# A change to a kernel

A Trainium2 kernel in Tile for eight cores. Each change is traced through the code before it is run; then its result is given, and at the end why.

## The inputs

From the reference program:

~~~python
kernel_name = 'mk_decoder_preln_d1_seqx_r2_706232'
~~~

The reference program's inputs, by name, type and shape, before any split over the cores:

~~~text
x: bfloat16 [1, 4096, 512]
ctx_1024: bfloat16 [1, 3202, 512]
L0_attn_qk_w: bfloat16 [512, 1024]
L0_attn_qk_b: bfloat16 [1024]
L0_attn_lepe_w: bfloat16 [3, 512, 512]
L0_attn_lepe_b: bfloat16 [512]
L0_xattn_Wk: bfloat16 [512, 512]
L0_xattn_Wv: bfloat16 [512, 512]
L0_xattn_bv: bfloat16 [512]
L0_xattn_Wq: bfloat16 [512, 512]
L0_xattn_bq: bfloat16 [512]
L0_xattn_Wo: bfloat16 [512, 512]
L0_xattn_bo: bfloat16 [512]
L0_ffn_w1: bfloat16 [2048, 512]
L0_ffn_b1: bfloat16 [2048]
L0_ffn_w2: bfloat16 [512, 2048]
L0_ffn_b2: bfloat16 [512]
~~~

## The kernel

This version passes the check below.

~~~python
import numpy as np
import concourse.bass as bass
import concourse.tile as tile
from concourse import mybir
from concourse.libnrt import PhysicalAddress, get_dma_mask_from_physical, logical_to_physical_core_id
BF = mybir.dt.bfloat16
I32 = mybir.dt.int32
F32 = mybir.dt.float32
AF = mybir.ActivationFunctionType
OP = mybir.AluOpType
AX = mybir.AxisListType
W8 = ("core_a", "core_b", "hbm")
N, D, H, KC = 4096, 512, 2048, 3202
R = N // 8
KT = 25
def input_shard_spec():
    return {
        "x": (None, W8, None),
        "L0_ffn_w1": (W8, None),
        "L0_ffn_w2": (W8, None),
        "L0_xattn_Wk": (None, W8),
        "L0_xattn_Wo": (W8, None),
    }
def _bf(a):
    import ml_dtypes
    return np.ascontiguousarray(a).astype(ml_dtypes.bfloat16)
def _tables():
    j = np.arange(256, dtype=np.float64)
    theta = (1.0 / np.float32(10000.0) ** (j.astype(np.float32) / np.float32(256))).astype(np.float32)
    ang = (np.arange(N, dtype=np.float32)[:, None] * theta[None, :]).astype(np.float64)
    cs = np.stack([np.cos(ang), np.sin(ang)], 0)
    rk = cs.reshape(2, 8, 4, 128, 256).transpose(1, 3, 0, 2, 4)
    rq = cs.reshape(2, 8, 512, 2, 128).transpose(1, 4, 0, 3, 2)
    return _bf(rk.reshape(8, 128, 2048)), _bf(rq.reshape(8, 128, 2048))
def kernel(tc, ins, outs):
    nc = tc.nc
    out = outs[0][:]
    ins = {k: v[:] for k, v in ins.items()}
    x = ins["x"][0]
    ctx = ins["ctx_1024"][0]
    qk_w, qk_b = ins["L0_attn_qk_w"], ins["L0_attn_qk_b"]
    lepe_w, lepe_b = ins["L0_attn_lepe_w"], ins["L0_attn_lepe_b"]
    Wk, Wv, bv = ins["L0_xattn_Wk"], ins["L0_xattn_Wv"], ins["L0_xattn_bv"]
    Wq, bq = ins["L0_xattn_Wq"], ins["L0_xattn_bq"]
    Wo, bo = ins["L0_xattn_Wo"], ins["L0_xattn_bo"]
    w1, b1, w2, b2 = (ins["L0_ffn_" + k] for k in ("w1", "b1", "w2", "b2"))
    rk_np, rq_np = _tables()
    rk_d = nc.inline_tensor(rk_np, name="rope_rows")
    rq_d = nc.inline_tensor(rq_np, name="rope_cols")
    id_d = nc.inline_tensor(_bf(np.eye(128)), name="ident_bf")
    hm = np.zeros((8, 128, 2, 8), np.float32)
    for r in range(8):
        for s_, q in enumerate((r - 1, r + 1)):
            if 0 <= q < 8:
                hm[r, :, s_, q] = 1.0
    hm_d = nc.inline_tensor(_bf(hm.reshape(8, 128, 16)), name="halo_mask")
    hs = np.zeros((128, 4, 8), np.float32)
    for p in range(128):
        for tl in range(4):
            hs[p, tl, (tl % 2) * 4 + p // 32] = 1.0 / N
    hs_d = nc.inline_tensor(hs.reshape(128, 32), name="head_sel")
    GR = [list(range(8))]
    GELU = "gelu_and_others"
    import contextlib
    with contextlib.ExitStack() as es:
        sb = es.enter_context(tc.sbuf_pool(name="sb", bufs=1))
        wk = es.enter_context(tc.sbuf_pool(name="wk", bufs=2))
        ps = es.enter_context(tc.psum_pool(name="ps", bufs=1))
        def T(shape, dt, name, **kw):
            return sb.tile(shape, dt, name=name, tag=kw.pop("tag", name), **kw)
        def P(shape, dt, tag, bufs):
            return ps.tile(shape, dt, name=tag, tag=tag, bufs=bufs)
        pid = nc.sync.partition_id()
        xt = T([128, 4, D], BF, "xt")
        ident = T([128, 128], BF, "ident")
        nc.scalar.preload_act_table_set("natural_log_exp_and_others")
        kbr = T([128, D], BF, "kbr")
        qkw = T([128, 4, 1024], BF, "qkw")
        def load_k(eng, c):
            eng.dma_start(out=qkw[:, c:c + 2, 512:1024],
                          in_=qk_w[c * 128:c * 128 + 256, 512:1024].rearrange("(c p) n -> p c n", p=128))
        def load_x(t):
            nc.sync.dma_start(out=xt[:, t, :], in_=x[t * 128:t * 128 + 128, :])
        for t in range(4):
            load_x(t)
        nc.scalar.dma_start(out=ident[:], in_=id_d[:, :])
        nc.gpsimd.dma_start(out=kbr[0:128:32, :], in_=qk_b[512:1024].unsqueeze(0).to_broadcast([4, D]))
        load_k(nc.scalar, 0)
        load_k(nc.scalar, 2)
        vec = T([28, 128], BF, "vec")
        for e in range(2):
            nc.sync.dma_start(
                out=vec[24 + 2 * e:26 + 2 * e, :],
                in_=qk_b[0:512].rearrange("(t p e) -> e t p", p=128, e=2)[e])
        rk = T([128, 2, 4, 256], BF, "rk")
        rq = T([128, 2, 2, 512], BF, "rq")
        nc.sync.dma_start(out=rk[:].rearrange("p a t j -> p (a t j)"), in_=rk_d[bass.ds(pid, 1), :, :].rearrange("o p f -> (o p) f"))
        nc.sync.dma_start(out=qkw[:, :, 0:512], in_=qk_w[:, 0:512].rearrange("(c p) n -> p c n", p=128))
        nc.gpsimd.dma_start(out=vec[0:16, :], in_=b1.rearrange("(t p) -> t p", p=128))
        nc.gpsimd.dma_start(out=vec[16:20, :], in_=bq.rearrange("(t p) -> t p", p=128))
        nc.gpsimd.dma_start(out=vec[20:24, :], in_=bv.rearrange("(t p) -> t p", p=128))
        lbB = T([128, D], BF, "lbB")
        nc.sync.dma_start(out=lbB[:], in_=lepe_b.unsqueeze(0).to_broadcast([128, D]))
        Wq_s = T([128, 4, D], BF, "Wq_s")
        Wv_s = T([128, 4, D], BF, "Wv_s")
        nc.sync.dma_start(out=Wq_s[:], in_=Wq.rearrange("(c p) n -> p c n", p=128))
        Wk_s = T([128, 4, 64], BF, "Wk_s")
        nc.sync.dma_start(out=Wk_s[:], in_=Wk.rearrange("(c p) n -> p c n", p=128))
        Wo_s = T([64, D], BF, "Wo_s")
        nc.sync.dma_start(out=Wo_s[:], in_=Wo[:, :])
        nc.sync.dma_start(out=Wv_s[:], in_=Wv.rearrange("(c p) n -> p c n", p=128))
        csh = T([100, 4, D], BF, "csh")
        nc.sync.dma_start(out=csh[:], in_=ctx[bass.ds(pid * 400, 400), :].rearrange("(j p) d -> p j d", p=100))
        lw = T([128, 3, 4, D], BF, "lw")
        for i in (1, 2, 0):
            nc.sync.dma_start(out=lw[:, i], in_=lepe_w[i].rearrange("(c p) n -> p c n", p=128))
            if i == 1:
                nc.sync.dma_start(out=rq[:].rearrange("p a t n -> p (a t n)"),
                                  in_=rq_d[bass.ds(pid, 1), :, :].rearrange("o p f -> (o p) f"))
        hmask = T([128, 2, 8], BF, "hmask")
        nc.sync.dma_start(out=hmask[:].rearrange("p s r -> p (s r)"), in_=hm_d[bass.ds(pid, 1), :, :].rearrange("o p f -> (o p) f"))
        hsel = T([128, 4, 8], F32, "hsel")
        nc.sync.dma_start(out=hsel[:].rearrange("p a b -> p (a b)"), in_=hs_d[:, :])
        ctNt = T([98, D], BF, "ctNt")
        for g in range(4):
            nc.sync.dma_start(out=ctNt[32 * g:32 * g + 2, :], in_=ctx[3200:3202, :])
        w1_s = T([128, 2, D], BF, "w1_s")
        w2_s = T([64, H], BF, "w2_s")
        eps = T([128, 1], F32, "eps")
        nc.vector.memset(eps[:], 1e-5)
        mhalf = T([128, 1], F32, "mhalf")
        nc.vector.memset(mhalf[:], -0.5)
        mone = T([128, 1], F32, "mone")
        nc.vector.memset(mone[:], -1.0)
        ones_b = T([128, 128], BF, "ones_b")
        nc.vector.memset(ones_b[:], 1.0)
        shA = T([128, 258], BF, "shA")
        shL = T([128, 2], F32, "shL")
        shM = T([128, 4, 64], BF, "shM")
        gM = T([128, 4, 512], BF, "gM")
        gA = T([128, 8, 258], BF, "gA")
        gL = T([128, 8, 2], F32, "gL")
        shKV = T([128, 268], BF, "shKV")
        gKV = T([128, 8, 268], BF, "gKV")
        shB = T([128, 4, 400], BF, "shB")
        gB = T([128, 4, 3200], BF, "gB")
        shC = T([128, 4, 256], BF, "shC")
        gC = T([128, 8, 4, 256], BF, "gC")
        shD = T([128, 16, 64], BF, "shD")
        def gather(cc, dst, src, sem, pat):
            inc = cc.remote_dma_broadcast_einops(dst[:], src[:], remote_sem=sem, repeat=pat)
            cc.wait_inc(sem, inc, acquire=[dst[:]])
        def ln_stats(src, np_, nm, pool=False):
            st = wk.tile([np_, 6], F32, name=nm + "st", tag="st", bufs=4)
            nc.vector.bn_stats(out=st[:], in_=src)
            mv = wk.tile([np_, 2], F32, name=nm + "mv", tag="mv", bufs=4)
            nc.vector.bn_aggr(out=mv[:], in_=st[:])
            rs = wk.tile([np_, 1], F32, name=nm + "rs", tag="rs", bufs=4)
            lg = wk.tile([np_, 1], F32, name=nm + "lg", tag="lg", bufs=4)
            if pool:
                nc.gpsimd.tensor_add(out=lg[:], in0=mv[:, 1:2], in1=eps[0:np_, :])
                nc.gpsimd.tensor_tensor(out=rs[:], in0=lg[:], in1=mhalf[0:np_, :], op=OP.pow)
            else:
                nc.scalar.activation(out=lg[:], in_=mv[:, 1:2], func=AF.Ln, bias=eps[0:np_, :])
                nc.scalar.activation(out=rs[:], in_=lg[:], func=AF.Exp, scale=-0.5)
            return mv, rs
        def layer_norm(src, dst, np_, nm, pool=False):
            mv, rs = ln_stats(src, np_, nm, pool)
            nc.vector.tensor_scalar(out=dst, in0=src, scalar1=mv[:, 0:1], scalar2=rs[:, 0:1],
                                    op0=OP.subtract, op1=OP.mult)
        es.enter_context(tc.manual_schedule(engines={mybir.EngineType.PE, mybir.EngineType.DVE, mybir.EngineType.Activation,
                                                      mybir.EngineType.Pool}))
        first = contextlib.ExitStack()
        cc = first.enter_context(tc.collective(replica_groups=GR, shared_outs=[t[:] for t in (gM, gA, gKV, gB)], sems=4))
        sM, sA, sKV, sB = cc.sems
        xn = T([128, 4, D], BF, "xn")
        xnT = T([128, 4, 514], BF, "xnT")
        kk = T([128, 4, 2, 256], BF, "kk")
        scr = T([128, 12, 4, 256], BF, "scr", tag="ctN")
        ra = scr[:, 0:4]
        ek, rk_, eq, rq_ = (scr[:, 4 + 2 * i:6 + 2 * i].rearrange("p a b j -> p (a b j)").rearrange("p (t n) -> p t n", t=4)
                            for i in range(4))
        krp = T([128, 4, 512], BF, "krp")
        pw = P([128, D], F32, "s", 2)
        def spin(n):
            for _ in range(n):
                nc.tensor.matmul(pw[:], lhsT=ones_b[:], rhs=ones_b[:, 0:1].to_broadcast([128, D]), start=True, stop=True)
        spin(9)
        pks = [P([128, D], F32, "acc", 4) for _ in range(4)]
        def kbias(t):
            nc.tensor.matmul(pks[t][:], lhsT=ones_b[32 * t:32 * t + 1, :], rhs=kbr[32 * t:32 * t + 1, :], start=True, stop=False)
        sts, mvs1, rss = {}, {}, {}
        def bn(key, src, np_):
            sts[key] = wk.tile([np_, 6], F32, name="ln1st", tag="st", bufs=4)
            nc.vector.bn_stats(out=sts[key][:], in_=src)
        def aggr(key, np_):
            mvs1[key] = wk.tile([np_, 2], F32, name="ln1mv", tag="mv", bufs=4)
            nc.vector.bn_aggr(out=mvs1[key][:], in_=sts[key][:])
        def rstd(key, np_):
            rss[key] = wk.tile([np_, 1], F32, name="ln1rs", tag="rs", bufs=4)
            lg = wk.tile([np_, 1], F32, name="ln1lg", tag="lg", bufs=4)
            nc.scalar.activation(out=lg[:], in_=mvs1[key][:, 1:2], func=AF.Ln, bias=eps[0:np_, :])
            nc.scalar.activation(out=rss[key][:], in_=lg[:], func=AF.Exp, scale=-0.5)
        def norm(t):
            nc.vector.tensor_scalar(out=xn[:, t, :], in0=xt[:, t, :], scalar1=mvs1[t][:, 0:1], scalar2=rss[t][:],
                                    op0=OP.subtract, op1=OP.mult)
        def x_tp(t):
            tp = P([128, 4, 128], BF, "t", 2)
            for c in range(4):
                nc.tensor.transpose(tp[:, c, :], xn[:, t, c * 128:(c + 1) * 128], ident[:])
            nc.scalar.copy(out=xnT[:, :, 1 + t * 128:1 + t * 128 + 128], in_=tp[:])
        kes = {}
        def kmm(t, c0=0, c1=4):
            for c in range(c0, c1):
                nc.tensor.matmul(pks[t][:], lhsT=xnT[:, c, 1 + t * 128:129 + t * 128], rhs=qkw[:, c, 512:1024],
                                 start=False, stop=(c == 3))
        def kexp(t):
            pke = pks[t][:].rearrange("p (j e) -> p e j", e=2)
            kes[t] = tuple(v[:, t].rearrange("p (e j) -> p e j", e=2) for v in (ek, rk_))
            nc.scalar.activation(out=kes[t][0], in_=pke, func=AF.Exp)
        def krelu(t):
            nc.scalar.activation(out=kes[t][1], in_=pks[t][:].rearrange("p (j e) -> p e j", e=2), func=AF.Relu)
        def kmin(t):
            nc.vector.tensor_scalar(out=kes[t][0], in0=kes[t][0], scalar1=1.0, scalar2=None, op0=OP.min)
        def kadd(t):
            nc.vector.tensor_add(out=kk[:, t, :, :], in0=kes[t][1], in1=kes[t][0])
        def rp(i, ts, eng):
            a, b = ((0, 0), (1, 1), (0, 1), (1, 0))[i]
            eng.tensor_mul(out=ra[:, i, ts], in0=kk[:, ts, a, :], in1=rk[:, b, ts, :])
        def rp_sub(ts):
            nc.vector.tensor_sub(out=krp[:, ts, 0:256], in0=ra[:, 0, ts], in1=ra[:, 1, ts])
        def rp_add(ts):
            nc.vector.tensor_add(out=krp[:, ts, 256:512], in0=ra[:, 2, ts], in1=ra[:, 3, ts])
        V, G = nc.vector, nc.gpsimd
        TS = [slice(t, t + 1) for t in range(4)]
        def rps(t):
            rp(1, TS[t], G)
            rp(0, TS[t], V)
            rp(3, TS[t], V)
            rp(2, TS[t], G if t < 3 else V)
        def rpa(t):
            rp_sub(TS[t])
            rp_add(TS[t])
        vecT = T([128, 28], F32, "vecT")
        vecTb = T([128, 28], BF, "vecTb")
        bn(0, xt[:, 0, :], 128)
        aggr(0, 128)
        rstd(0, 128)
        bn(1, xt[:, 1, :], 128)
        aggr(1, 128)
        rstd(1, 128)
        norm(0)
        x_tp(0)
        for t in range(4):
            kbias(t)
        norm(1)
        x_tp(1)
        kmm(0)
        bn(2, xt[:, 2, :], 128)
        aggr(2, 128)
        rstd(2, 128)
        bn(3, xt[:, 3, :], 128)
        aggr(3, 128)
        rstd(3, 128)
        norm(2)
        kexp(0)
        kmm(1, 0, 2)
        x_tp(2)
        kmm(1, 2, 4)
        norm(3)
        krelu(0)
        x_tp(3)
        nc.gpsimd.tensor_copy(out=shKV[:, 260:264], in_=xnT[:, :, 512])
        nc.gpsimd.tensor_copy(out=shKV[:, 264:268], in_=xnT[:, :, 1])
        kexp(1)
        krelu(1)
        kmm(2)
        tp = P([128, 28], BF, "t", 2)
        nc.tensor.transpose(tp[:], vec[:], ident[0:28, 0:28])
        kmm(3)
        kmin(0)
        kadd(0)
        kexp(2)
        krelu(2)
        kmin(1)
        rps(0)
        kadd(1)
        kexp(3)
        krelu(3)
        nc.vector.tensor_copy(out=vecT[:], in_=tp[:])
        nc.vector.tensor_copy(out=vecTb[:], in_=tp[:])
        rpa(0)
        kmin(2)
        rps(1)
        kadd(2)
        rpa(1)
        kmin(3)
        rps(2)
        kadd(3)
        rpa(2)
        rps(3)
        rpa(3)
        qT = T([128, 2, 2, R], BF, "qT")
        pqs = {}
        def qmm(bi):
            e, tl = divmod(bi, 2)
            pqs[bi] = P([128, R], F32, "acc", 4)
            for c in range(4):
                w = qkw[:, c, tl * 256:tl * 256 + 256].rearrange("p (j e) -> p e j", e=2)[:, e, :]
                nc.tensor.matmul(pqs[bi][:], lhsT=w, rhs=xnT[:, c, 1:513], start=(c == 0), stop=(c == 3))
        def qexp(bi):
            qe, qr = eq[:, bi], rq_[:, bi]
            nc.scalar.activation(out=qe, in_=pqs[bi][:], func=AF.Exp, bias=vecT[:, 24 + bi:25 + bi])
            nc.scalar.activation(out=qr, in_=pqs[bi][:], func=AF.Relu, bias=vecT[:, 24 + bi:25 + bi])
        def qsum(bi):
            e, tl = divmod(bi, 2)
            qe, qr = eq[:, bi], rq_[:, bi]
            nc.vector.tensor_scalar(out=qe, in0=qe, scalar1=1.0, scalar2=None, op0=OP.min)
            nc.vector.tensor_add(out=qT[:, e, tl, :], in0=qr, in1=qe)
        xl = T([128, 4, D], F32, "xl")
        kvB = T([128, 4, 64], BF, "kvB")
        for t in range(2):
            nc.gpsimd.tensor_add(out=xl[:, t, :], in0=xt[:, t, :], in1=lbB[:])
        qmm(0)
        qmm(1)
        qexp(0)
        pM = P([128, 4, 64], F32, "s", 2)
        for c in range(4):
            for e in range(4):
                nc.tensor.matmul(pM[:, c, :], lhsT=Wq_s[:, e, c * 128:c * 128 + 128], rhs=Wk_s[:, e, :],
                                 start=(e == 0), stop=(e == 3))
        nc.scalar.copy(out=shM[:], in_=pM[:])
        tp = P([128, 4, 64], BF, "t", 2)
        for c in range(4):
            nc.tensor.transpose(tp[:, c, :], Wo_s[:, c * 128:c * 128 + 128], ident[0:64, 0:64])
        WoT = T([128, 4, 64], BF, "WoT")
        nc.scalar.copy(out=WoT[:], in_=tp[:])
        qexp(1)
        qmm(2)
        pU = P([128, 4 * 64 + 2], F32, "s", 2)
        for c in range(4):
            for f in range(4):
                nc.tensor.matmul(pU[:, c * 64:c * 64 + 64], lhsT=Wv_s[:, f, c * 128:c * 128 + 128], rhs=WoT[:, f, :],
                                 start=(f == 0), stop=(f == 3))
        for i, w in enumerate((Wk_s, WoT)):
            for o in (0, 64):
                for e in range(4):
                    v = 16 + 4 * i + e
                    nc.tensor.matmul(pU[o:o + 64, 256 + i:257 + i], lhsT=w[:, e, :], rhs=vecTb[:, v:v + 1],
                                     start=(e == 0), stop=(e == 3))
        qexp(2)
        pkv = P([128, 260], F32, "s", 2)
        for hp in range(4):
            for t in range(4):
                for o in (0, 64):
                    nc.tensor.matmul(pkv[o:o + 64, hp * 64:hp * 64 + 64], lhsT=krp[:, t, hp * 128 + o:hp * 128 + o + 64],
                                     rhs=xn[:, t, hp * 128 + o:hp * 128 + o + 64], start=(t == 0), stop=(t == 3))
        for tl in range(4):
            for t in range(4):
                nc.tensor.matmul(pkv[:, 256 + tl:257 + tl], lhsT=kk[:, t, tl // 2, (tl % 2) * 128:(tl % 2) * 128 + 128],
                                 rhs=ones_b[:, 0:1], start=(t == 0), stop=(t == 3))
        qsum(0)
        nc.vector.tensor_copy(out=shKV[:, 0:260], in_=pkv[:])
        nc.scalar.copy(out=shA[:], in_=pU[:])
        gather(cc, gKV, shKV, sKV, "R p f -> S p R f")
        gather(cc, gM, shM, sM, "R p c f -> S p c (R f)")
        gather(cc, gA, shA, sA, "R p f -> S p R f")
        m_trig = cc.last_trigger
        qsum(1)
        qsum(2)
        qmm(3)
        qexp(3)
        qa = T([128, 4, R], BF, "qa", tag="krp")
        qb = T([128, 4, R], BF, "qb", tag="kk")
        nc.gpsimd.tensor_mul(out=qb[:, 2:4], in0=qT[:, 0], in1=rq[:, 1])
        nc.vector.tensor_mul(out=qa[:, 0:2], in0=qT[:, 0], in1=rq[:, 0])
        qsum(3)
        pcs = {}
        def conv(t, i0, i1):
            if i0 == 0:
                pcs[t] = P([128, D], F32, "acc", 4)
            pc = pcs[t]
            for i in range(i0, i1):
                tap, c = (1, 2, 0)[i // 4], i % 4
                nc.tensor.matmul(pc[:], lhsT=xnT[:, c, t * 128 + tap:t * 128 + tap + 128], rhs=lw[:, tap, c, :],
                                 start=(i == 0), stop=(i == 11))
        def conv_out(t):
            nc.vector.tensor_tensor(out=xl[:, t, :], in0=pcs[t][:], in1=xl[:, t, :], op=OP.add)
        def csh_tp(c):
            tp = P([128, 4, 100], BF, "t", 2)
            for j in range(4):
                nc.tensor.transpose(tp[:, j, :], csh[:, j, c * 128:c * 128 + 128], ident[0:100, 0:100])
            nc.scalar.copy(out=shB[:, c, :], in_=tp[:].rearrange("p j n -> p (j n)"))
        csh_tp(0)
        conv(0, 0, 2)
        csh_tp(1)
        conv(0, 2, 4)
        conv(0, 4, 6)
        csh_tp(2)
        conv(0, 6, 8)
        csh_tp(3)
        conv(1, 0, 12)
        qrT = T([128, 4, R], BF, "qrT", tag="csh")
        nc.gpsimd.tensor_mul(out=qa[:, 2:4], in0=qT[:, 1], in1=rq[:, 1])
        nc.vector.tensor_mul(out=qb[:, 0:2], in0=qT[:, 1], in1=rq[:, 0])
        gather(cc, gB, shB, sB, "R p c f -> S p c (R f)")
        nc.vector.tensor_add(out=qrT[:, 2:4, :], in0=qb[:, 0:2], in1=qb[:, 2:4])
        kv4 = scr[:, 0:2].rearrange("p a b j -> p (a b j)")[:, 0:1040].rearrange("p (r n) -> p r n", r=4)
        kvf = T([128, 2, 260], F32, "kvf", tag="kk")
        hp_ = T([128, 2, 4, 8], BF, "hp_")
        nc.vector.tensor_add(out=kv4, in0=gKV[:, 0:4, 0:260], in1=gKV[:, 4:8, 0:260])
        nc.vector.tensor_tensor(out=hp_[:], in0=gKV[:, :, 260:268].rearrange("p r (s c) -> p s c r", s=2),
                                in1=hmask[:].unsqueeze(2).to_broadcast([128, 2, 4, 8]), op=OP.mult)
        nc.vector.tensor_add(out=kvf[:], in0=kv4[:, 0:2], in1=kv4[:, 2:4])
        with nc.allow_low_precision("one term of each sum is not zero"):
            for s_, col in enumerate((0, 513)):
                nc.vector.tensor_reduce(out=xnT[:, :, col], in_=hp_[:, s_], axis=AX.X, op=OP.add)
        nc.vector.tensor_add(out=kvf[:, 0], in0=kvf[:, 0], in1=kvf[:, 1])
        kvs = kvf[:, 0, 0:256].rearrange("p (a b) -> p a b", a=4)
        kmB = T([128, 4, 8], BF, "kmB")
        nc.vector.tensor_tensor(out=kmB[:], in0=hsel[:], in1=kvf[:, 0, 256:260].unsqueeze(2).to_broadcast([128, 4, 8]),
                                op=OP.mult)
        nc.scalar.mul(out=kvB[:], in_=kvs, mul=1.0 / 64)
        for t in range(2, 4):
            nc.gpsimd.tensor_add(out=xl[:, t, :], in0=xt[:, t, :], in1=lbB[:])
        first.close()
        nc.vector.tensor_sub(out=qrT[:, 0:2, :], in0=qa[:, 0:2], in1=qa[:, 2:4])
        ctN = T([128, KT, D], BF, "ctN")
        boB = T([128, D], BF, "boB")
        b2B = T([128, D], BF, "b2B")
        def late_load(**kw):
            d = nc.sync.dma_start(**kw)
            tc.add_manual_dep(d.ins, m_trig.ins.name,
                              mybir.DependencyInfo(mybir.DependencyClass.Sync, mybir.DependencyReason.DATA),
                              reason="after the sends")
        late_load(out=w1_s[:], in_=w1.rearrange("(j p) d -> p j d", p=128))
        for q in range(5):
            late_load(out=ctN[:, 5 * q:5 * q + 5, :],
                      in_=ctx[640 * q:640 * q + 640, :].rearrange("(k p) d -> p k d", p=128))
        late_load(out=w2_s[:], in_=w2[:, :])
        late_load(out=boB[:], in_=bo.unsqueeze(0).to_broadcast([128, D]))
        late_load(out=b2B[:], in_=b2.unsqueeze(0).to_broadcast([128, D]))
        al1 = T([128, 2], F32, "al1")
        al2 = T([64, 1], F32, "al2")
        absb = T([128, 2 * D], BF, "absb", tag="krp")
        def w1_abs(j):
            nc.scalar.activation(out=absb[:, j * D:j * D + D], in_=w1_s[:, j, :], func=AF.Abs, scale=1.0 / D,
                                 accum_out=al1[:, j:j + 1])
        def w1_sign(j):
            nc.scalar.sign(out=w1_s[:, j], in_=w1_s[:, j])
            if j:
                nc.scalar.copy(out=shL[:], in_=al1[:])
        sgn = T([64, 2, H], BF, "sgn", tag="Wv_s")
        def w2_alpha():
            nc.vector.tensor_reduce(out=al2[:], in_=w2_s[:], axis=AX.X, op=OP.add, apply_absolute_value=True)
            nc.vector.tensor_scalar(out=al2[:], in0=al2[:], scalar1=1.0 / H, scalar2=None, op0=OP.mult)
        def w2_sign():
            for i, op in enumerate((OP.is_gt, OP.is_lt)):
                nc.vector.tensor_scalar(out=sgn[:, i, :], in0=w2_s[:], scalar1=0.0, scalar2=al2[:, 0:1], op0=op, op1=OP.mult)
            nc.vector.tensor_sub(out=w2_s[:], in0=sgn[:, 0, :], in1=sgn[:, 1, :])
        def w1_tp(c):
            tp = P([128, 2, 128], BF, "t", 2)
            for j in range(2):
                nc.tensor.transpose(tp[:, j, :], w1_s[:, j, c * 128:c * 128 + 128], ident[:])
            nc.scalar.copy(out=shC[:, c, :], in_=tp[:].rearrange("p j n -> p (j n)"))
        def w2_tp(g):
            tp = P([128, 8, 64], BF, "t", 2)
            for i in range(8):
                ht = 8 * g + i
                nc.tensor.transpose(tp[:, i, :], w2_s[:, ht * 128:ht * 128 + 128], ident[0:64, 0:64])
            nc.scalar.copy(out=shD[:, 8 * g:8 * g + 8, :], in_=tp[:])
        pz = P([128, 4, 8], F32, "t", 2)
        for t in range(4):
            for tl in range(4):
                nc.tensor.matmul(pz[:, t, :], lhsT=qT[:, tl // 2, tl % 2, t * 128:t * 128 + 128], rhs=kmB[:, tl, :],
                                 start=(tl == 0), stop=(tl == 3))
        zz = T([128, 4, 8], F32, "zz")
        nc.vector.tensor_scalar(out=zz[:], in0=pz[:], scalar1=1e-6, scalar2=None, op0=OP.add)
        nc.vector.reciprocal(out=zz[:], in_=zz[:])
        x1 = T([128, 4, D], F32, "x1")
        HR = 256
        x1T_ = T([128, 2, 4, HR], BF, "x1T", tag="xn")
        x1T = [x1T_[:, h] for h in range(2)]
        def attn_mm(tt, tag, bufs):
            pa = [P([128, 2, 4, 64], F32, tag, bufs) for _ in range(2)]
            for t in (2 * tt, 2 * tt + 1):
                for hp in range(4):
                    for s_ in range(2):
                        o = slice(64 * s_, 64 * s_ + 64)
                        nc.tensor.matmul(pa[s_][:, t % 2, hp, :], lhsT=qrT[o, hp, t * 128:t * 128 + 128],
                                         rhs=kvB[o, hp, :], start=True, stop=True)
            return pa
        def attn_mul(t):
            xv = x1[:, t, :].rearrange("p (h s e) -> p s h e", s=2, e=64)
            zv = zz[:, t, :].rearrange("p (h s) -> p s h", s=2)
            for s_ in range(2):
                nc.vector.tensor_tensor(out=xv[:, s_], in0=pas[t // 2][s_][:, t % 2],
                                        in1=zv[:, s_].unsqueeze(2).to_broadcast([128, 4, 64]), op=OP.mult)
        mvs = {}
        def attn_stats(ts):
            st = {}
            for t in ts:
                nc.vector.tensor_add(out=x1[:, t, :], in0=x1[:, t, :], in1=xl[:, t, :])
            for t in ts:
                st[t] = wk.tile([128, 6], F32, name="ln2st", tag="st", bufs=4)
                nc.vector.bn_stats(out=st[t][:], in_=x1[:, t, :])
            for t in ts:
                mvs[t] = wk.tile([128, 2], F32, name="ln2mv", tag="mv", bufs=4)
                nc.vector.bn_aggr(out=mvs[t][:], in_=st[t][:])
        def attn_norm(ts):
            rsv, xbv = {}, []
            for t in ts:
                lg = wk.tile([128, 1], F32, name="ln2lg", tag="lg", bufs=4)
                rsv[t] = wk.tile([128, 1], F32, name="ln2rs", tag="rs", bufs=4)
                nc.scalar.activation(out=lg[:], in_=mvs[t][:, 1:2], func=AF.Ln, bias=eps[:])
                nc.scalar.activation(out=rsv[t][:], in_=lg[:], func=AF.Exp, scale=-0.5)
            for t in ts:
                xb = wk.tile([128, D], BF, name="xb", tag="xb")
                nc.vector.tensor_scalar(out=xb[:], in0=x1[:, t, :], scalar1=mvs[t][:, 0:1], scalar2=rsv[t][:, 0:1],
                                        op0=OP.subtract, op1=OP.mult)
                xbv.append(xb)
            return xbv
        def attn_tp(t, xb):
            tp = P([128, 4, 128], BF, "t", 2)
            for c in range(4):
                nc.tensor.transpose(tp[:, c, :], xb[:, c * 128:c * 128 + 128], ident[:])
            nc.scalar.copy(out=x1T[t // 2][:, :, (t % 2) * 128:(t % 2) * 128 + 128], in_=tp[:])
        pas = [attn_mm(0, "s", 2)]
        conv(0, 8, 12)
        conv_out(1)
        attn_mul(0)
        attn_mul(1)
        conv_out(0)
        attn_stats((0, 1))
        xbs = attn_norm((0, 1))
        conv(2, 0, 12)
        conv_out(2)
        ctTt = T([128, 4, 98], BF, "ctTt")
        nc.gpsimd.memset(ctTt[:], 0.0)
        tp = P([128, 4, 2], BF, "t", 2)
        for c in range(4):
            nc.tensor.transpose(tp[:, c, :], ctNt[0:2, c * 128:c * 128 + 128], ident[0:2, 0:2])
        for g in range(4):
            nc.scalar.copy(out=ctTt[:, :, 32 * g:32 * g + 2], in_=tp[:])
        conv(3, 0, 8)
        attn_tp(0, xbs[0])
        conv(3, 8, 9)
        attn_tp(1, xbs[1])
        conv(3, 9, 12)
        conv_out(3)
        cq = T([128, 4], F32, "cq")
        gA2 = gA[:, :, 256].rearrange("p (t s) -> p s t", s=2)
        for s_ in range(2):
            nc.scalar.copy(out=cq[s_ * 64:s_ * 64 + 64, :], in_=gA2[s_ * 64:s_ * 64 + 64, s_, :])
        gU = gA[:, :, 0:256].rearrange("p r (c n) -> p r c n", c=4)
        bvo = T([128, D], F32, "bvo", tag="kk")
        SC = 1.0 / float(np.sqrt(512.0))
        qpT_ = T([128, 2] + [4, HR], BF, "qpT", tag="rk")
        qpT = [qpT_[:, h] for h in range(2)]
        prb = [[T([128, 8, 2, HR], BF, f"pr{h}a", tag=("lw", "qkw")[h]), T([128, 5, 2, HR], BF, f"pr{h}b")] for h in range(2)]
        lsum_ = T([128, 2, 2, HR], F32, "lsum", tag="Wq_s")
        lsum = [lsum_[:, h] for h in range(2)]
        rl = T([128, 4], F32, "rl")
        lok = T([128, 4], BF, "lok")
        co_ = T([128, 2] + [4, HR], BF, "co", tag="Wv_s")
        co = [co_[:, h] for h in range(2)]
        x2 = T([128, 4, D], F32, "x2", tag="xl")
        x2T_ = T([128, 2] + [4, HR], BF, "x2T", tag="xnT")
        x2T = [x2T_[:, h] for h in range(2)]
        def qproj(h):
            for tl in range(4):
                pq = P([128, HR], F32, "st"[tl % 2], 2)
                for c in range(4):
                    nc.tensor.matmul(pq[:], lhsT=gM[:, c, tl * 128:tl * 128 + 128], rhs=x1T[h][:, c, :],
                                     start=(c == 0), stop=(c == 3))
                nc.scalar.activation(out=qpT[h][:, tl, :], in_=pq[:], func=AF.Identity, bias=cq[:, tl:tl + 1])
        def pr(h, kp):
            return prb[h][0][:, kp] if kp < 8 else prb[h][1][:, kp - 8]
        def keys(kt):
            return 128 if kt < KT else 98
        def sums(h):
            hl = wk.tile([128, 2, HR], BF, name="hl", tag="xb")
            nc.vector.tensor_add(out=lsum[h][:, 0], in0=lsum[h][:, 0], in1=lsum[h][:, 1])
            nc.vector.tensor_copy(out=hl[:, 0], in_=lsum[h][:, 0])
            nc.vector.tensor_sub(out=hl[:, 1], in0=lsum[h][:, 0], in1=hl[:, 0])
            pl = P([128, 2], F32, "t", 2)
            for t in range(2):
                for i in range(2):
                    nc.tensor.matmul(pl[:, t:t + 1], lhsT=hl[:, i, t * 128:t * 128 + 128], rhs=ones_b[:, 0:1],
                                     start=(i == 0), stop=(i == 1))
            hs_ = slice(2 * h, 2 * h + 2)
            nc.vector.tensor_scalar(out=lok[:, hs_], in0=pl[:], scalar1=1e-16, scalar2=None, op0=OP.is_gt)
            nc.vector.scalar_tensor_tensor(out=lok[:, hs_], in0=pl[:], scalar=1e24, in1=lok[:, hs_],
                                           op0=OP.is_lt, op1=OP.mult)
            nc.vector.reciprocal(out=rl[:, hs_], in_=pl[:])
        def cross(h, inject, tail=None):
            lag = 4 + 2 * h
            tail = tail or {}
            pv = [P([128, HR], F32, "acc", 4) for _ in range(4)]
            def pv_mm(kp):
                for kt in (2 * kp, 2 * kp + 1):
                    for dt in range(4):
                        ps_ = slice(0, 128) if kt < KT else slice(32 * dt, 32 * dt + 2)
                        l = ctN[:, kt, dt * 128:dt * 128 + 128] if kt < KT else ctNt[ps_, dt * 128:dt * 128 + 128]
                        nc.tensor.matmul(pv[dt][:], lhsT=l, rhs=pr(h, kp)[ps_, kt % 2, :], start=(kt == 0), stop=(kt == KT))
            for kp in range(13):
                sp = P([128, 2, HR], F32, "s", 2)
                for kt in (2 * kp, 2 * kp + 1):
                    kn = keys(kt)
                    for c in range(4):
                        l = gB[:, c, kt * 128:kt * 128 + 128] if kt < KT else ctTt[:, c, :]
                        nc.tensor.matmul(sp[0:kn, kt % 2, :], lhsT=l, rhs=qpT[h][:, c, :], start=(c == 0), stop=(c == 3))
                p = pr(h, kp)
                if kp < 12:
                    nc.scalar.activation(out=p, in_=sp[:], func=AF.Exp, scale=SC)
                    if kp == 0:
                        nc.vector.tensor_copy(out=lsum[h], in_=p)
                    else:
                        nc.vector.tensor_add(out=lsum[h], in0=lsum[h], in1=p)
                else:
                    nc.scalar.activation(out=p[:, 0], in_=sp[:, 0], func=AF.Exp, scale=SC)
                    nc.scalar.activation(out=p[0:98, 1], in_=sp[0:98, 1], func=AF.Exp, scale=SC)
                    nc.vector.tensor_add(out=lsum[h][:, 0], in0=lsum[h][:, 0], in1=p[:, 0])
                    nc.vector.tensor_add(out=lsum[h][0:2, 1], in0=lsum[h][0:2, 1], in1=p[0:2, 1])
                if kp >= lag:
                    pv_mm(kp - lag)
                if kp in inject:
                    inject[kp]()
            for i in range(lag):
                if i == 2:
                    sums(h)
                pv_mm(13 - lag + i)
                if i in tail:
                    tail[i]()
            return pv
        def co_out(h, pv):
            for dt in range(4):
                eng = nc.scalar.copy if dt % 2 else nc.vector.tensor_copy
                eng(out=co[h][:, dt, :], in_=pv[dt][:])
        def oproj_mm(t, tag="s", bufs=2):
            h, o = t // 2, (t % 2) * 128
            pu = P([128, 8, 64], F32, tag, bufs)
            for c in range(4):
                nc.tensor.matmul(pu[:], lhsT=co[h][:, c, o:o + 128], rhs=gU[:, :, c, :], start=(c == 0), stop=(c == 3))
            nc.vector.scalar_tensor_tensor(out=x2[:, t, :], in0=pu[:].rearrange("p r n -> p (r n)"), scalar=rl[:, t:t + 1],
                                           in1=x1[:, t, :], op0=OP.mult, op1=OP.add)
            xb = wk.tile([128, D], BF, name="xb", tag="xb")
            layer_norm(x2[:, t, :], xb[:], 128, f"ln3_{t}", pool=True)
            nc.gpsimd.tensor_add(out=x2[:, t, :], in0=x2[:, t, :], in1=b2B[:])
            return xb
        def oproj_tp(t, xb):
            h, o = t // 2, (t % 2) * 128
            tp = P([128, 4, 128], BF, *(("t", 2) if t < 2 else ("acc", 4)))
            for c in range(4):
                nc.tensor.transpose(tp[:, c, :], xb[:, c * 128:c * 128 + 128], ident[:])
            nc.vector.tensor_copy(out=x2T[h][:, :, o:o + 128], in_=tp[:])
        dg = T([64, 8, 64], BF, "dg", tag="Wo_s")
        def diag_bvo():
            nc.vector.tensor_tensor(out=dg[:], in0=ident[0:64, 0:64].unsqueeze(1).to_broadcast([64, 8, 64]),
                                    in1=gA[0:64, :, 257:258].to_broadcast([64, 8, 64]), op=OP.mult)
        def add_bvo():
            pbv = P([128, 8, 64], F32, "t", 2)
            nc.tensor.matmul(pbv[:], lhsT=ones_b[0:64, :], rhs=dg[:], start=True, stop=True)
            nc.vector.tensor_tensor(out=bvo[:], in0=pbv[:].rearrange("p r n -> p (r n)"), in1=boB[:], op=OP.add)
            for t in range(4):
                nc.gpsimd.tensor_add(out=x1[:, t, :], in0=x1[:, t, :], in1=bvo[:])
        def send_c():
            with tc.collective(replica_groups=GR, shared_outs=[gC[:], gL[:]], sems=2) as cc:
                gather(cc, gC, shC, cc.sems[0], "R p c f -> S p R c f")
                gather(cc, gL, shL, cc.sems[1], "R p f -> S p R f")
        late = {}
        def later(key, fn):
            late[key] = fn()
        qproj(0)
        pas += [attn_mm(1, "acc", 4)]
        attn_mul(2)
        attn_mul(3)
        def steps(*fns):
            return lambda: [f() for f in fns]
        flag = T([1, 1], I32, "flag")
        flf = T([1, 1], F32, "flf")
        def count_good():
            pfl = P([1, 4], F32, "t", 2)
            nc.tensor.matmul(pfl[:], lhsT=ones_b[:, 0:1], rhs=lok[:], start=True, stop=True)
            nc.vector.tensor_reduce(out=flf[:], in_=pfl[:], axis=AX.X, op=OP.add)
            nc.vector.tensor_copy(out=flag[:], in_=flf[:])
        pv0 = cross(0, {1: lambda: attn_stats((2, 3)), 3: lambda: xbs.extend(attn_norm((2, 3))), 4: w2_alpha,
                        5: steps(lambda: attn_tp(2, xbs[2]), lambda: w1_abs(0)),
                        6: steps(lambda: attn_tp(3, xbs[3]), lambda: w1_abs(1)),
                        7: steps(lambda: w1_sign(0), diag_bvo), 8: steps(lambda: w1_sign(1), add_bvo),
                        9: steps(lambda: w1_tp(0), w2_sign), 10: lambda: w1_tp(1), 11: lambda: qproj(1), 12: lambda: w1_tp(2)})
        co_out(0, pv0)
        pv1 = cross(1, {1: lambda: later(0, lambda: oproj_mm(0, "t")), 2: lambda: later(1, lambda: oproj_mm(1, "t")),
                        3: steps(lambda: w1_tp(3), send_c), 6: lambda: oproj_tp(0, late[0]), 7: lambda: oproj_tp(1, late[1]),
                        8: lambda: w2_tp(0), 9: lambda: w2_tp(1)},
                    {2: steps(count_good, lambda: nc.scalar.preload_act_table_set(GELU))})
        obt = T([128, 4, D], BF, "obt", tag="rq")
        hTt = [T([128, 16, HR], BF, f"hT{h}", tag=("lw", "qkw")[h]) for h in range(2)]
        def ffn1(h, inject):
            for ht in range(16):
                r, j = divmod(ht, 2)
                ph = P([128, HR], F32, "st"[ht % 2], 2)
                for c in range(4):
                    nc.tensor.matmul(ph[:], lhsT=gC[:, r, c, j * 128:j * 128 + 128], rhs=x2T[h][:, c, :],
                                     start=(c == 0), stop=(c == 3))
                nc.scalar.activation(out=hTt[h][:, ht, :], in_=ph[:], func=AF.Gelu,
                                     scale=gL[:, r, j:j + 1], bias=vecT[:, ht:ht + 1])
                if ht in inject:
                    inject[ht]()
        def guarded():
            m_ = T([128, 4], F32, "m_")
            l_ = T([128, 4], F32, "l_")
            ac = T([128, 4, D], F32, "ac", tag="ctN")
            nc.vector.memset(m_[:], -3e38)
            nc.vector.memset(l_[:], 0.0)
            nc.vector.memset(ac[:], 0.0)
            ct2 = T([128, 2, D], BF, "ct2", tag="pr1b")
            ct, ctT = ct2[:, 0], ct2[:, 1].rearrange("p (c k) -> p c k", c=4)
            def block(ctile, ctt, kn):
                for t in range(4):
                    h, o = t // 2, (t % 2) * 128
                    sp = P([128, 128], F32, "s", 2)
                    for c in range(4):
                        nc.tensor.matmul(sp[:, 0:kn], lhsT=qpT[h][:, c, o:o + 128], rhs=ctt[:, c, 0:kn],
                                         start=(c == 0), stop=(c == 3))
                    mx = wk.tile([128, 4], F32, name="mx", tag="mx")
                    nc.vector.tensor_reduce(out=mx[:, 0:1], in_=sp[:, 0:kn], axis=AX.X, op=OP.max)
                    nc.vector.tensor_max(mx[:, 1:2], mx[:, 0:1], m_[:, t:t + 1])
                    nc.vector.tensor_scalar(out=mx[:, 2:3], in0=mx[:, 1:2], scalar1=-SC, scalar2=None, op0=OP.mult)
                    nc.scalar.activation(out=mx[:, 3:4], in_=m_[:, t:t + 1], func=AF.Exp, scale=SC, bias=mx[:, 2:3])
                    nc.vector.tensor_copy(out=m_[:, t:t + 1], in_=mx[:, 1:2])
                    pe = wk.tile([128, 128], BF, name="pe", tag="pe")
                    rs = wk.tile([128, 1], F32, name="prs", tag="prs")
                    nc.scalar.activation(out=pe[:, 0:kn], in_=sp[:, 0:kn], func=AF.Exp, scale=SC, bias=mx[:, 2:3],
                                         accum_out=rs[:])
                    nc.vector.scalar_tensor_tensor(out=l_[:, t:t + 1], in0=l_[:, t:t + 1], scalar=mx[:, 3:4],
                                                   in1=rs[:], op0=OP.mult, op1=OP.add)
                    tp = P([128, 128], BF, "t", 2)
                    nc.tensor.transpose(tp[0:kn, :], pe[:, 0:kn], ident[:])
                    pT = wk.tile([128, 128], BF, name="pT", tag="pT")
                    nc.vector.tensor_copy(out=pT[0:kn, :], in_=tp[0:kn, :])
                    pv = P([128, D], F32, "t", 2)
                    nc.tensor.matmul(pv[:], lhsT=pT[0:kn, :], rhs=ctile[0:kn, :], start=True, stop=True)
                    nc.vector.scalar_tensor_tensor(out=ac[:, t, :], in0=ac[:, t, :], scalar=mx[:, 3:4],
                                                   in1=pv[:], op0=OP.mult, op1=OP.add)
            block(ctNt, ctTt, 2)
            with tc.For_i(0, KT * 128, 128) as i:
                nc.sync.dma_start(out=ct, in_=ctx[bass.ds(i, 128), :])
                tp = P([128, 4, 128], BF, "t", 2)
                for c in range(4):
                    nc.tensor.transpose(tp[:, c, :], ct[:, c * 128:c * 128 + 128], ident[:])
                nc.vector.tensor_copy(out=ctT, in_=tp[:])
                block(ct, ctT, 128)
            nc.vector.reciprocal(out=l_[:], in_=l_[:])
            nc.vector.memset(rl[:], 1.0)
            for t in range(4):
                h, o = t // 2, (t % 2) * 128
                xb = wk.tile([128, D], BF, name="xb", tag="xb")
                nc.vector.tensor_scalar(out=xb[:], in0=ac[:, t, :], scalar1=l_[:, t:t + 1], scalar2=None, op0=OP.mult)
                tp = P([128, 4, 128], BF, "t", 2)
                for c in range(4):
                    if h:
                        nc.tensor.matmul(pv1[c][:, o:o + 128], lhsT=xb[:, c * 128:c * 128 + 128], rhs=ident[:], start=True, stop=True)
                    else:
                        nc.tensor.transpose(tp[:, c, :], xb[:, c * 128:c * 128 + 128], ident[:])
                if h == 0:
                    nc.vector.tensor_copy(out=co[h][:, :, o:o + 128], in_=tp[:])
            for t in range(2):
                oproj_tp(t, oproj_mm(t))
            nc.scalar.preload_act_table_set(GELU)
        good = nc.values_load(flag[0:1, 0:1], min_val=0, max_val=512,
                              skip_runtime_bounds_check_because="a count of 512 zeros and ones")
        with tc.If(good != 512):
            guarded()
        co_out(1, pv1)
        big = T([128, 12288], BF, "big", tag="gB")
        gD = big[:, 0:8192].rearrange("p (r h n) -> p r h n", r=8, h=16)
        evB = big[:, 8192:12288].rearrange("p (e r n) -> p e r n", e=2, r=8)
        with tc.collective(replica_groups=GR, shared_outs=[gD], sems=1) as cc:
            gather(cc, gD, shD, cc.sems[0], "R p c f -> S p R c f")
        ffn1(0, {3: lambda: later(2, lambda: oproj_mm(2, "acc", 4)), 4: lambda: later(3, lambda: oproj_mm(3, "acc", 4)),
                 12: lambda: oproj_tp(2, late[2]), 14: lambda: oproj_tp(3, late[3])})
        def to_root(cc, sem, dst, src):
            for arm in tc.SwitchCoreId([mybir.EngineType.Pool], n=128):
                rank = arm.logical % 8
                phys = [logical_to_physical_core_id(arm.logical - rank + i, arm.node_id_4) % 128 for i in range(8)]
                masks = [get_dma_mask_from_physical(q, phys[0]) for q in phys]
                if rank == 0:
                    cc.wait_entry_barrier(synchronizes=[dst])
                    cc.wait_inc(sem, sum(m.bit_count() for m in masks[1:]), acquire=[dst])
                    continue
                root = PhysicalAddress.from_phys(phys[0], node_id=arm.node_id_4)
                cc.remote_dma(dst[:, rank], src, remote_sem=sem, pid=root.pnc, routing_id=root.rid,
                              dma_engine_mask=masks[rank])
        evA = T([128, 2, 8, D], BF, "evA", tag="ctN")
        evC = T([128, 2, 8, 256], BF, "evC", tag="pr0b")
        with tc.collective(replica_groups=GR, shared_outs=[evA[:], evC[:], evB], sems=6) as cc:
            pieces = [(0, 0, D, evA[:, 0]), (1, 0, D, evA[:, 1]), (2, 0, 256, evC[:, 0]), (2, 256, 256, evC[:, 1]), (3, 0, 256, evB[:, 0]), (3, 256, 256, evB[:, 1])]
            for i, (t, n0, nn, ev) in enumerate(pieces):
                h, o = t // 2, (t % 2) * 128
                if i == 2:
                    ffn1(1, {})
                po_ = P([128, 8, 64], F32, "acc", 4)
                po = po_[:, 0:nn // 64]
                for ht in range(16):
                    nc.tensor.matmul(po, lhsT=hTt[h][:, ht, o:o + 128], rhs=gD[:, n0 // 64:(n0 + nn) // 64, ht, :],
                                     start=(ht == 0), stop=(ht == 15))
                ob = obt[:, t, n0:n0 + nn]
                nc.vector.tensor_tensor(out=ob, in0=po.rearrange("p r n -> p (r n)"), in1=x2[:, t, n0:n0 + nn], op=OP.add)
                to_root(cc, cc.sems[i], ev, ob)
                ov = out[0].rearrange("(r t p) d -> t p r d", r=8, p=128)[t][:, :, n0:n0 + nn]
                with tc.If(pid == 0):
                    nc.sync.dma_start(out=ov[:, 0], in_=ob)
                    nc.sync.dma_start(out=ov[:, 1:8], in_=ev[:, 1:8])
~~~

## The check

Each version is built for the chip and then run in the instruction-level simulator with its race detector on. The run must end, and the outputs must be finite and agree with the reference within bounds. A version can fail by a data race, a semaphore race, a deadlock, NaN or inf, wrong values, a read of memory that it has not written, or a refusal by the build. The simulator fills memory that was never written with NaN and refuses most reads of bytes that still belong to an earlier tile. Tile gives a tile its slot at its first write; tiles of one tag take their slots in the order in which the code first writes them, while other ready work may be reordered; a deadlock over slots is found when the kernel is built.

## Change 1, to the kernel above

~~~diff
--- before.py
+++ after.py
@@ -112,11 +112,11 @@
         csh = T([100, 4, D], BF, "csh")
         nc.sync.dma_start(out=csh[:], in_=ctx[bass.ds(pid * 400, 400), :].rearrange("(j p) d -> p j d", p=100))
         lw = T([128, 3, 4, D], BF, "lw")
-        for i in (1, 2, 0):
-            nc.sync.dma_start(out=lw[:, i], in_=lepe_w[i].rearrange("(c p) n -> p c n", p=128))
-            if i == 1:
-                nc.sync.dma_start(out=rq[:].rearrange("p a t n -> p (a t n)"),
-                                  in_=rq_d[bass.ds(pid, 1), :, :].rearrange("o p f -> (o p) f"))
+        def load_lw(i):
+            return nc.sync.dma_start(out=lw[:, i], in_=lepe_w[i].rearrange("(c p) n -> p c n", p=128))
+        load_lw(1)
+        load_lw(2)
+        nc.sync.dma_start(out=rq[:].rearrange("p a t n -> p (a t n)"), in_=rq_d[bass.ds(pid, 1), :, :].rearrange("o p f -> (o p) f"))
         hmask = T([128, 2, 8], BF, "hmask")
         nc.sync.dma_start(out=hmask[:].rearrange("p s r -> p (s r)"), in_=hm_d[bass.ds(pid, 1), :, :].rearrange("o p f -> (o p) f"))
         hsel = T([128, 4, 8], F32, "hsel")
@@ -360,7 +360,11 @@
                 nc.tensor.matmul(pkv[:, 256 + tl:257 + tl], lhsT=kk[:, t, tl // 2, (tl % 2) * 128:(tl % 2) * 128 + 128],
                                  rhs=ones_b[:, 0:1], start=(t == 0), stop=(t == 3))
         qsum(0)
-        nc.vector.tensor_copy(out=shKV[:, 0:260], in_=pkv[:])
+        kv_copy = nc.vector.tensor_copy(out=shKV[:, 0:260], in_=pkv[:])
+        def after(d, other, why):
+            tc.add_manual_dep(d.ins, other.ins.name,
+                              mybir.DependencyInfo(mybir.DependencyClass.Sync, mybir.DependencyReason.DATA), reason=why)
+        after(load_lw(0), kv_copy, "behind k^T v on the DMA queues")
         nc.scalar.copy(out=shA[:], in_=pU[:])
         gather(cc, gKV, shKV, sKV, "R p f -> S p R f")
         gather(cc, gM, shM, sM, "R p c f -> S p c (R f)")
@@ -404,9 +408,8 @@
         nc.gpsimd.tensor_mul(out=qa[:, 2:4], in0=qT[:, 1], in1=rq[:, 1])
         nc.vector.tensor_mul(out=qb[:, 0:2], in0=qT[:, 1], in1=rq[:, 0])
         gather(cc, gB, shB, sB, "R p c f -> S p c (R f)")
-        nc.vector.tensor_add(out=qrT[:, 2:4, :], in0=qb[:, 0:2], in1=qb[:, 2:4])
         kv4 = scr[:, 0:2].rearrange("p a b j -> p (a b j)")[:, 0:1040].rearrange("p (r n) -> p r n", r=4)
-        kvf = T([128, 2, 260], F32, "kvf", tag="kk")
+        kvf = T([128, 2, 260], F32, "kvf", tag="xn")
         hp_ = T([128, 2, 4, 8], BF, "hp_")
         nc.vector.tensor_add(out=kv4, in0=gKV[:, 0:4, 0:260], in1=gKV[:, 4:8, 0:260])
         nc.vector.tensor_tensor(out=hp_[:], in0=gKV[:, :, 260:268].rearrange("p r (s c) -> p s c r", s=2),
@@ -417,6 +420,7 @@
                 nc.vector.tensor_reduce(out=xnT[:, :, col], in_=hp_[:, s_], axis=AX.X, op=OP.add)
         nc.vector.tensor_add(out=kvf[:, 0], in0=kvf[:, 0], in1=kvf[:, 1])
         kvs = kvf[:, 0, 0:256].rearrange("p (a b) -> p a b", a=4)
+        nc.vector.tensor_add(out=qrT[:, 2:4, :], in0=qb[:, 0:2], in1=qb[:, 2:4])
         kmB = T([128, 4, 8], BF, "kmB")
         nc.vector.tensor_tensor(out=kmB[:], in0=hsel[:], in1=kvf[:, 0, 256:260].unsqueeze(2).to_broadcast([128, 4, 8]),
                                 op=OP.mult)
@@ -429,10 +433,7 @@
         boB = T([128, D], BF, "boB")
         b2B = T([128, D], BF, "b2B")
         def late_load(**kw):
-            d = nc.sync.dma_start(**kw)
-            tc.add_manual_dep(d.ins, m_trig.ins.name,
-                              mybir.DependencyInfo(mybir.DependencyClass.Sync, mybir.DependencyReason.DATA),
-                              reason="after the sends")
+            after(nc.sync.dma_start(**kw), m_trig, "after the sends")
         late_load(out=w1_s[:], in_=w1.rearrange("(j p) d -> p j d", p=128))
         for q in range(5):
             late_load(out=ctN[:, 5 * q:5 * q + 5, :],
~~~

### Trace

1. The diff, hunk by hunk.
 - Hunk 1: the `lw` loop becomes `load_lw(i)`. Taps 1 and 2 load up front, tap 0 does not, and the `rq` load moves from after tap 1 to after tap 2.
 - Hunk 2: the copy into `shKV[:, 0:260]` gets the name `kv_copy`. A helper `after` adds a manual dependency, and `load_lw(0)` is issued here on the sync queue with an edge to `kv_copy`.
 - Hunk 3: the `qrT[:, 2:4]` add is removed from before `kv4`, and `kvf` changes from tag `kk` to tag `xn`.
 - Hunk 4: the `qrT[:, 2:4]` add reappears after the second `kvf` add.
 - Hunk 5: `late_load` calls `after` with `m_trig`.

2. Tap coverage. Does every tap of `lw` still have a writer before its first read in the code? `conv` picks `tap, c = (1, 2, 0)[i // 4], i % 4`. The calls `conv(0, 0, 2)`, `conv(0, 2, 4)`, `conv(0, 4, 6)` and `conv(0, 6, 8)` use i = 0..7, hence taps 1 and 2 only. The first use of tap 0 is i = 8 of `conv(1, 0, 12)`, which reads `lw[:, 0, 0, :]`. That stands after the gathers, and `load_lw(0)` stands before `gather(cc, gKV, ...)`. The writer is therefore traced before the reader, and the dependency is an ordinary read after write on `lw[:, 0]`. `load_lw` closes over `lw` and `lepe_w`, both unchanged, and each tap is 4*512 bf16 = 4096 bytes per partition. All three taps are filled.

3. The `rq` move. The first readers are the Pool multiply `in1=rq[:, 1]` and the DVE multiply `in1=rq[:, 0]`, both after `qexp(3)`. The load comes far earlier in the code, with the same shapes and the same `bass.ds(pid, 1)`. It only starts later on the queue.

4. Direction and cycle of the new edge. `after(d, other, why)` passes `d.ins` and `other.ins.name`. This is the argument order of the old `late_load`, whose purpose was that the load comes after the trigger. So `load_lw(0)` waits for `kv_copy`. Could `kv_copy` wait for `load_lw(0)`? `kv_copy` reads `pkv`, whose matmuls read `krp`, `xn`, `kk` and `ones_b`. None of these reads `lw`. On PE the `pkv` matmuls stand before every `conv`, and manual scheduling keeps PE, DVE, Activation and Pool in code order. On DVE, `kv_copy` follows `qsum(0)`, which needs `qexp(0)` and so `qmm(0)`, `vecT` and `qkw`. Nothing there needs tap 0.

5. The sync queue behind the wait. Does anything that `kv_copy` needs sit behind the waiting load on SP? The input loads up front (`xt`, `qkw`, `rk`, `vec`, `lbB`, `Wq_s` through `ctNt`) are coded before it and have no waits on compute, since their tiles are first users of their slots. The sync DMAs coded after it are the `late_load` calls, which themselves wait on `m_trig`, and the output stores. Even if SP were reordered, these are not inputs to `kv_copy`. PE stalls at i = 8 of `conv(1, 0, 12)` until the load lands, and the load needs only DVE work that does not depend on that PE instruction. No loop forms.

6. A sync DMA inside the open `first` collective. It writes `lw`, while the shared outputs are `gM`, `gA`, `gKV` and `gB`. Is a plain DMA disturbing beside remote sends? The Trainium skill's hang condition joins crossbar transposes with remote writes, and this copy is a plain `rearrange` with a contiguous last dimension, not a transpose. The last collective of the kernel also issues `nc.sync.dma_start` inside its block, so the builder has a form for it.

7. `kvf` under tag `xn`: order of first writes. The tag now holds `xn` (4*512*2 = 4096 bytes), `kvf` (2*260*4 = 2080 bytes) and `x1T_` (2*4*256*2 = 4096 bytes), with `bufs=1`. `xn` is first written by `norm(0)`. `kvf` is first written by `nc.vector.tensor_add(out=kvf[:], in0=kv4[:, 0:2], ...)`, and `x1T_` by the copy in `attn_tp(0, xbs[0])`. That is also the code order, and the slot stays at 4096 bytes.

8. Does `kvf` take its slot while `xn` is alive? Readers of `xn` are the transposes in `x_tp` and `rhs=xn[:, t, hp * 128 + o:...]` in the `pkv` matmuls. The last is t = 3, hp = 3, o = 64, before `kv_copy`. The halo copies into `shKV[:, 260:268]` read `xnT`, a different tile. The slot is free once the `pkv` matmuls end, and these wait for nothing that `kvf` produces.

9. Does `x1T_` take it while `kvf` is alive? Readers of `kvf` are the in-place DVE add, `kmB` through `kvf[:, 0, 256:260]`, and the ACT `nc.scalar.mul(out=kvB[:], in_=kvs, ...)`. All precede `attn_tp(0, ...)` in the code. The ACT write of `x1T_` waits on the DVE `kmB` read, which does not depend on `x1T`. `qproj(0)`, the first reader of `x1T`, comes later still.

10. The `kk` tag after the move: `kk`, `qb`, `bvo`. `qb` is last read by the moved `qrT[:, 2:4]` add. Previously `kvf` needed `qb` dead before its first write, so leaving `kvf` in `kk` with the add after it would have waited in a circle on DVE: the `kvf` add would wait for a `qb` reader behind it in the same queue. The tag change removes this, because `kvf` no longer needs the `kk` slot. `bvo` is written in `add_bvo`, at step 8 of `cross(0, ...)`, long after the moved add.

11. The moved add itself. It reads `qb[:, 0:2]` (DVE multiply) and `qb[:, 2:4]` (Pool multiply), both earlier. It writes `qrT`, tag `csh`, 4*512*2 = 4096 bytes, needing `csh` free, whose last readers are the transposes of `csh_tp(3)`. Those are on PE before `conv(1, 0, 12)` and do not wait on this DVE point. `qrT[:, 0:2]` is written after `first.close()` and `attn_mm(0, ...)` reads both halves afterwards. DVE now waits on `gKV` before this add. The sends by all cores depend on `kv_copy`, `shM`, `shA` and `shB`, none behind the moved add.

12. Neighbours on DVE. The Trainium skill warns that a same-engine read after write needs a wait even in order. The moved add sits between the `kvf` add and `kmB`, which reads `kvf[:, 0, 256:260]`. Tile tracks that dependency by the access, and `kvf` is still one tile under one name, so the wait is generated as before. The operands start at partition 0, so the two-quadrant hang does not arise.

13. `late_load` through `after`: same queue, same edge, same trigger. `m_trig` is still set from `cc.last_trigger` after `gA`, and `after` is defined earlier. `ctN` takes the slot of `scr`, whose `kv4` view is last read by the `kvf` add, unaffected by the tag change.

14. Weighing. No value changes, and no reader precedes its writer. The riskiest new access is `kvf` in the slot of `xn`, closed by the `pkv` matmuls standing before `kv_copy` on one side and by the `kvB` multiply and the `kmB` product standing before `attn_tp(0, xbs[0])` on the other. The delayed tap 0 is closed by its first use at i = 8 of `conv(1, 0, 12)`. What remains open is only a builder rule on the manual edge from a DVE copy to a DMA, for which nothing printed shows a refusal. The version is expected to pass.

Verdict before the run: it passes the check (chance of passing: 91 in 100).

### Result

The version passed the check.

## Why change 1 passed

A near version deadlocked:

~~~text
concourse.bass_interp.DeadlockException: Deadlock detected!
Tile kvf_540 (needed by I-544, InstTensorTensor from kernel.py::417) is waiting for a slot of tag 'kk' of pool 'sb' (bufs=1); all of that tag's slots are held by qb_484.
Tile ctN_555 (needed by I-559, InstDMACopy from kernel.py::436) is waiting for a slot of tag 'ctN' (without tag= or offset=, a tile's tag is its name) of pool 'sb' (bufs=1); all of that tag's slots are held by scr_184.
If the tiles on a line above must be live at the same time, raise bufs= for their tag or give some of them another tag.
[cut]
~~~

From that version to this one:

~~~diff
--- before.py
+++ after.py
@@ -410,5 +410,5 @@
         gather(cc, gB, shB, sB, "R p c f -> S p c (R f)")
         kv4 = scr[:, 0:2].rearrange("p a b j -> p (a b j)")[:, 0:1040].rearrange("p (r n) -> p r n", r=4)
-        kvf = T([128, 2, 260], F32, "kvf", tag="kk")
+        kvf = T([128, 2, 260], F32, "kvf", tag="xn")
         hp_ = T([128, 2, 4, 8], BF, "hp_")
         nc.vector.tensor_add(out=kv4, in0=gKV[:, 0:4, 0:260], in1=gKV[:, 4:8, 0:260])
~~~

The change most easily breaks at the slot for `kvf`. With manual scheduling, DVE issues in code order, and the add into `qrT[:, 2:4, :]`, the last reader of `qb`, now stands after both `kvf` adds. `qb` has `tag="kk"`, and the pool has `bufs=1`. `kvf` in that tag would need `qb` released before its first write, by an instruction behind that write on the same engine.

The near version keeps `tag="kk"` and shows this circle: `kvf_540`, needed by I-544, waits for a slot held by `qb_484`. The message's second line, `ctN_555` behind `scr_184`, is likely a consequence: `kv4` is a view of `scr`, and the stuck `kvf` add still has to read it.

The line `kvf = T([128, 2, 260], F32, "kvf", tag="xn")` breaks the circle. `xn` is last read by the `pkv` matmuls, which feed `kv_copy`. The next user, `x1T_`, is first written in `attn_tp(0, xbs[0])`, after the `kvB` multiply and the `kmB` product have been coded. The deciding rule has two halves: a slot is given at first write, as the section on the check says, and it is held until the last accessor is done, which fits the slot that the message shows held by `qb_484`. The near version yields no program, so nothing of it reaches a chip.

The trace in hindsight. The forecast was right. Steps 7 to 10 decided it, and step 10 described the near version's circle before its message was shown.

Step 2 is false in "That stands after the gathers": `conv(1, 0, 12)` follows three of the four in `first`, and `gather(cc, gB, ...)` comes after it. Step 5 is false in "The sync DMAs coded after it are the `late_load` calls ... and the output stores": `guarded()` also issues a sync load into `ct`. Neither changes the conclusion, since `load_lw(0)` stands before `conv(1, 0, 12)` in either case and `kv_copy` does not need the load into `ct`.

The pass settles the doubt left in step 14, whether the builder accepts the manual edge from a DVE copy to a DMA.

To carry over. When an instruction is moved later on an engine kept in code order, check whether it is the last reader of a tile whose single slot a tile written between the old and the new place needs.
